# Image and text token fusion with attention and a routed expert feed-forward

A Trainium2 kernel in raw Bass, and a series of changes to it. Each change is traced through the code, then its result is given.

Eight batch items are first turned into attention output, normalised statistics and a top-one expert choice per token, and the rows are written to DRAM. `tables` then packs the tokens into blocks of 256 slots that share one expert, and the last phase walks these blocks in pairs, slot `r` being the block's parity. In it SP loads an expert's weights into `raw[r]`, ACT copies them to the rounded part `wh[r]`, DVE subtracts to get the remainder `wl[r]`, PE runs both matrix products in PSUM, and GpSimd gathers and scatters token rows. Each block raises `s_wh` and `s_wl` twice, once for the upper weights (columns `0:2 * FF`) and once for the lower ones, and waits on these counts together with `s_raw`, `s_y` and `s_hl` order the engines.

## The inputs

The reference program's inputs, by name, type and shape:

~~~text
x: float32 [8, 3, 84, 84]
x_txt: int32 [8, 128]
L0_tok_curve: int32 [256, 2]
L0_tok_proj_w: float32 [192, 3]
L0_tok_proj_b: float32 [192]
L0_txt_quantum_params: float32 [8000, 3, 6, 2]
L0_txt_post_w: float32 [192, 6]
L0_txt_post_b: float32 [192]
L0_attn_qkv_w: float32 [576, 192]
L0_attn_proj_w: float32 [192, 192]
L0_attn_proj_b: float32 [192]
L0_ffn_router_w: float32 [192, 8]
L0_ffn_wi: float32 [8, 192, 768]
L0_ffn_wo: float32 [8, 768, 192]
~~~

## The kernel

This version passes the check below. Parts that the changes do not touch are left out, as marked.

~~~python
from contextlib import ExitStack
import numpy as np
import concourse.bass as bass
from concourse import mybir
F32 = mybir.dt.float32
F32R = mybir.dt.float32r
BF16 = mybir.dt.bfloat16
I32 = mybir.dt.int32
U32 = mybir.dt.uint32
ALU = mybir.AluOpType
ACT = mybir.ActivationFunctionType
AX = mybir.AxisListType
P = 128
B = 8
NIMG, NTXT = 256, 128
NT = 3
TILES = B * NT
TOKENS = TILES * P
D = 192
G2 = 96
HD = 16
FF = 768
FC = FF // P
E = 8
BLK = 256
ST = BLK // P
NBLK = 20
LAST_MIN = (TILES * P // BLK - 1) // 2
NTILE = NBLK * ST
NQ = 6
LAYERS = 3
NPAR = LAYERS * NQ * 2
IMG = 84
CH = 3
VOCAB = 8000
NF = 11
NG = 12
ONE_IMG, ONE_TXT = 3, 10
RA = 3 * NG
RB0 = 64
RB = 3 * NF
RT = RB0 + RB
DL = D + E
C_D, C_RS, C_NM = D, D + E, D + E + 1
RW = D + E + 2
OUT_OF_BOUNDS = 1 << 20
LN_EPS = 1e-5
DEN_EPS = 1e-6
SCALE = HD ** -0.5
PI = 3.1415925
MAGIC = 1.5 * 2.0 ** 23
TWO_PI_HI = 6.28125
TWO_PI_LO = 2 * np.pi - 6.28125
W_COLS = FF + FF + FC * D
PAULI = {"X": (1, 0), "Z": (0, 1), "Y": (1, 1)}
def ap(base, offset, dims):
    return bass.AP(tensor=base.tensor, offset=base.offset + offset, ap=[list(base.ap[0])] + [list(d) for d in dims])
def x5_terms():
    terms = []
    for s1 in "XZY":
        for s5 in "XYZ":
            for s0 in "ZXY":
                (f0, g0), (f1, g1), (f5, g5) = PAULI[s0], PAULI[s1], PAULI[s5]
                x0, z0, x1, z1, w = f0 ^ f5, g1 ^ g5, f0 ^ f1 ^ f5, g0 ^ g1 ^ g5, g0 ^ g5
                ys = [s0, s1, s5].count("Y")
                xz = x0 * z0 + x1 * z1 + f1 * w + f5 * w
                sign = 1 if (ys - xz) % 4 == 0 else -1
                terms.append((x0 * 8 + z0 * 4 + x1 * 2 + z1, f1 * 4 + f5 * 2 + w, sign))
    return terms
# ... lines 70 to 88 left out
class Chain:
    def __init__(self, engine, sem):
        self.engine, self.sem, self.n = engine, sem, 0
    def step(self, ins):
        self.n += 1
        ins.then_inc(self.sem, 1)
        return self.n
    def wait(self, n=None):
        self.engine.wait_ge(self.sem, self.n if n is None else n)
    def link(self, ins):
        self.step(ins)
        self.wait()
def fusion_kernel(nc, pixels, curve, txt_ids, qparams, wf, qkv_wT, proj_w, proj_wT, proj_b, router_w, wi, wo, out):
    out_rows = out.rearrange("b n d -> (b n) d")
    rows = nc.dram_tensor("rows", (TOKENS, RW), F32, kind="Internal").ap()
    ctx = ExitStack()
    with ctx:
        def sb(name, shape, dt=F32):
            return ctx.enter_context(nc.sbuf_tensor(name, shape, dt))
        def sem(name):
            return ctx.enter_context(nc.semaphore(name))
        bank = [ctx.enter_context(nc.psum_tensor(f"bank{i}", [P, 512], F32)) for i in range(8)]
# ... lines 111 to 203 left out
        cnt = sb("cnt", [P, E])
        cnt_i = sb("cnt_i", [P, E], I32)
        blk_end = sb("blk_end", [P, E])
        first_tile = sb("first_tile", [P, E])
        r_i = sb("r_i", [P, NT], I32)
        lo_i = sb("lo_i", [P, NT], I32)
        hi_i = sb("hi_i", [P, NT], I32)
        lo_f = sb("lo_f", [P, TILES])
        tile_f = sb("tile_f", [P, TILES])
        lane_f = sb("lane_f", [P, NTILE])
        fill_f = sb("fill_f", [P, NTILE])
        cnt_j = sb("cnt_j", [P, E], I32)
        ones_e = sb("ones_e", [P, E])
        hi_f = sb("hi_f", [P, TILES])
        oh_all = sb("oh_all", [P, TILES, E], BF16)
        oh_lo = sb("oh_lo", [P, TILES, P], BF16)
        oh_hi = sb("oh_hi", [P, TILES, 3, NTILE], BF16)
        tl = sb("tl", [P, TILES, E])
        gidf = sb("gidf", [P, NTILE])
        sidf = sb("sidf", [P, NTILE])
        gid = sb("gid", [P, NTILE], I32)
        sid = sb("sid", [P, NTILE], I32)
        be = sb("be", [1, NBLK, E])
        bef = sb("bef", [1, NBLK])
        blk_expert = sb("blk_expert", [1, NBLK], I32)
        n_last = sb("n_last", [1, 1], I32)
        last_pair = sb("last_pair", [1, 1], I32)
        raw = [sb(f"raw{i}", [P, W_COLS]) for i in range(2)]
        wh = [sb(f"wh{i}", [P, W_COLS], F32R) for i in range(2)]
        wl = [sb(f"wl{i}", [P, W_COLS], F32R) for i in range(2)]
        gr = [sb(f"gr{i}", [P, ST], I32) for i in range(2)]
        sr = [sb(f"sr{i}", [P, ST], I32) for i in range(2)]
        hs = [sb(f"hs{i}", [P, ST, RW]) for i in range(2)]
        xn = [sb(f"xn{i}", [P, ST, 256]) for i in range(2)]
        xh = [sb(f"xh{i}", [P, 2 * BLK], F32R) for i in range(2)]
        xl = [sb(f"xl{i}", [P, BLK], F32R) for i in range(2)]
        hh = [sb(f"hh{i}", [P, FC, BLK], F32R) for i in range(2)]
        hl = [sb(f"hl{i}", [P, FC, BLK], F32R) for i in range(2)]
        ed = [sb(f"ed{i}", [P, ST, E]) for i in range(2)]
# ... lines 243 to 290 left out
        s_sd2 = sem("s_sd2")
        s_oh = sem("s_oh")
        s_rk = sem("s_rk")
        s_slot = sem("s_slot")
        s_lo = sem("s_lo")
        s_ohlo = sem("s_ohlo")
        s_rows = [sem(f"s_rows{i}") for i in range(2)]
        s_cnt = sem("s_cnt")
        s_ohhi = sem("s_ohhi")
        s_inv = sem("s_inv")
        s_tab = sem("s_tab")
        s_raw = [sem(f"s_raw{i}") for i in range(2)]
        s_wh = sem("s_wh")
        s_wl = sem("s_wl")
        s_gidx = sem("s_gidx")
        s_issue = sem("s_issue")
        s_sidx = sem("s_sidx")
        s_hs = [sem(f"s_hs{i}") for i in range(2)]
        s_res = sem("s_res")
        s_xn = sem("s_xn")
        s_x = sem("s_x")
        s_xh = sem("s_xh")
        s_xl = sem("s_xl")
        s_u = sem("s_u")
        s_hh = sem("s_hh")
        s_hl = sem("s_hl")
        s_y = sem("s_y")
        s_exp = sem("s_exp")
        s_pr = sem("s_pr")
        s_yr = sem("s_yr")
        s_fin = [sem(f"s_fin{i}") for i in range(2)]
        def pairs(engine, body, last):
            for r in range(2):
                body(0, r, first=True)
            with engine.Fori(1, last) as j:
                for r in range(2):
                    body(j, r)
            for r in range(2):
                body(last, r, tail=True)
        block_ = ctx.enter_context(nc.Block())
        K0, K1, MM, Q0, Q1, D0, D1, HB = bank
        HT = (HB, D0, D1)
        PP, YY, UU = bank[0], bank[7], bank[1:7]
        @block_.sync
        def _(sp):
            sp.dma_start(crv[:, :, :], curve.rearrange("(n p) c -> p n c", p=P)).then_inc(s_small, 16)
            sp.dma_start(ids[:, :], txt_ids).then_inc(s_small, 16)
            sp.dma_start(wfs[:, :, :], wf.rearrange("(g p) j -> p g j", g=2)).then_inc(s_wload, 16)
            sp.dma_start(ir[:, :, D:DL], router_w.rearrange("(g p) e -> p g e", g=2)).then_inc(s_wload, 16)
            sp.dma_start(pb[:, :], proj_b).then_inc(s_wload, 16)
            sp.dma_start(wq_in[:, :, :], qkv_wT.rearrange("(g p) d -> p g d", g=2)).then_inc(s_wload, 16)
            sp.dma_start(pw[:, :, :], proj_w.rearrange("(g p) d -> p g d", g=2)).then_inc(s_wload, 16)
            sp.dma_start(pr[:, :, 0:D], proj_wT.rearrange("(g p) d -> p g d", g=2)).then_inc(s_wload, 16)
            def load_weights(e, r):
                sp.dma_start(raw[r][:, 0:FF], wi[bass.ds(e, 1), 0:P, :]).then_inc(s_raw[r], 16)
                sp.dma_start(raw[r][0:64, FF:2 * FF], wi[bass.ds(e, 1), P:D, :]).then_inc(s_raw[r], 16)
                sp.dma_start(raw[r][64:P, FF:2 * FF], wi[bass.ds(e, 1), P:D, :]).then_inc(s_raw[r], 16)
                sp.dma_start(raw[r][:, 2 * FF:W_COLS].rearrange("p (c d) -> p c d", c=FC),
                             wo[bass.ds(e, 1), :, :].rearrange("o (c p) d -> (o p) c d", p=P))\
                  .then_inc(s_raw[r], 16)
            for b in range(B):
                sp.wait_ge(s_slot, b + 1)
                sp.dma_start(rows[b * NT * P:(b + 1) * NT * P, :].rearrange("(t p) d -> p t d", p=P),
                             row[b % 2][:, :, :]).then_inc(s_rows[b % 2], 16)
            def block(j, r, first=False):
                if not first:
                    sp.wait_ge(s_wh, 2 * (2 * j + r) - 2)
                    sp.wait_ge(s_wl, 2 * (2 * j + r) - 2)
                e = sp.value_load(blk_expert[0:1, bass.ds(2 * j + r, 1)], min_val=0, max_val=E - 1)
                load_weights(e, r)
            sp.wait_ge(s_tab, 1)
            end = sp.value_load(last_pair[0:1, 0:1], min_val=0, max_val=NBLK // 2 - 1 - LAST_MIN) + LAST_MIN
            for r in range(2):
                block(0, r, True)
            with sp.Fori(1, end + 1) as j:
                for r in range(2):
                    block(j, r)
        @block_.gpsimd
        def _(pool):
            ch = Chain(pool, s_pool)
            g = nc.gpsimd
            pool.wait_ge(s_small, 32)
            for b in range(B):
                g.indirect_dma_start(out=prm[:, b, :], out_offset=None, in_=qparams,
                                     in_offset=bass.IndirectOffsetOnAxis(ap=ids[:, b:b + 1].bitcast(U32), axis=0),
                                     bounds_check=VOCAB - 1, oob_is_err=False).then_inc(s_prm, 16)
            pool.wait_ge(s_pixid, 1)
            for n in range(2):
                g.indirect_dma_start(out=pixg[:, n, :], out_offset=None, in_=pixels,
                                     in_offset=bass.IndirectOffsetOnAxis(ap=pix_id[:, n:n + 1].bitcast(U32), axis=0),
                                     bounds_check=IMG * IMG - 1, oob_is_err=False).then_inc(s_pix[n], 16)
            g.memset(ones_mean[:, :], 1.0 / D).then_inc(s_const, 1)
# ... lines 383 to 392 left out
            g.memset(ap(one_hot_row[:, :], NF, [[NG, 3]]), 1.0).then_inc(s_const, 1)
            g.affine_select(out=ident[:, :], in_=ident[:, :], compare_op=ALU.not_equal, fill=1.0, base=0,
                            pattern=[[-1, P]], channel_multiplier=1).then_inc(s_const, 1)
            g.affine_select(out=ir[:, :, 0:D], in_=ir[:, :, 0:D], compare_op=ALU.not_equal, fill=1.0, base=0,
                            pattern=[[G2, 2], [-1, D]], channel_multiplier=1).then_inc(s_const, 1)
            g.affine_select(out=tri[:, :], in_=tri[:, :], compare_op=ALU.is_ge, fill=0.0, base=0,
# ... lines 399 to 404 left out
            g.affine_select(out=ksum_sel[:, :], in_=ksum_sel[:, :], compare_op=ALU.is_ge, fill=0.0, base=-NF,
                            pattern=[[0, G2]], channel_multiplier=1).then_inc(s_const, 1)
            for j, first in enumerate((2 * NG, RB0 + 2 * NF)):
                g.affine_select(out=lo_rows[:, j:j + 1], in_=lo_rows[:, j:j + 1], compare_op=ALU.is_ge, fill=0.0,
                                base=-first, pattern=[[0, 1]], channel_multiplier=1).then_inc(s_const, 1)
            g.iota(iota_lane[:, :], pattern=[[1, P]], base=0, channel_multiplier=0,
                   allow_small_or_imprecise_dtypes=True).then_inc(s_const, 1)
            g.iota(iota_p[:, :], pattern=[[0, 1]], base=0, channel_multiplier=1,
                   allow_small_or_imprecise_dtypes=True).then_inc(s_const, 1)
            g.iota(iota_t[:, :], pattern=[[1, TILES]], base=0, channel_multiplier=0,
                   allow_small_or_imprecise_dtypes=True).then_inc(s_const, 1)
            g.iota(iota_blk[:, :, :], pattern=[[1, NBLK], [0, E]], base=0, channel_multiplier=0,
                   allow_small_or_imprecise_dtypes=True).then_inc(s_const, 1)
            g.iota(expert_key[:, :, :], pattern=[[0, NT], [-1, E]], base=E, channel_multiplier=0,
# ... lines 419 to 421 left out
            def th(a, layer):
                return a[:, :, :].rearrange("p t (l q r) -> p t l q r", l=LAYERS, r=2)[:, :, layer, :, 0]
            def ph(a, layer):
                return a[:, :, :].rearrange("p t (l q r) -> p t l q r", l=LAYERS, r=2)[:, :, layer, :, 1]
            def mul(o, a, b_):
                return g.tensor_tensor(o, a, b_, ALU.mult)
            def F(j, c, n=1):
                v = fz[:, :, j:j + n, c]
                return v
            def N(j, n=1):
                return fn[:, :, j:j + n, 3]
# ... lines 433 to 514 left out
            for b in range(B):
                pool.wait_ge(s_lo, b + 1)
                for t in range(NT):
                    n = b * NT + t
                    g.tensor_scalar(oh_lo[:, n, :], iota_lane[:, :], lo_f[:, n:n + 1], None, ALU.is_equal)\
                     .then_inc(s_ohlo, 1)
            def gather(j, r, first=False):
                b = 2 * j + r
                if not first:
                    pool.wait_ge(s_xn, 4 * b - 4)
                    pool.wait_ge(s_exp, 2 * b - 2)
                    pool.wait_ge(s_res, b - 1)
                g.tensor_copy(gr[r][:, :], gid[:, bass.ds(ST * b, ST)]).then_inc(s_gidx, 1)
                pool.wait_ge(s_gidx, b + 1)
                pool.sem_inc(s_issue, 1)
                for s_ in range(ST):
                    g.indirect_dma_start(out=hs[r][:, s_, :], out_offset=None, in_=rows,
                                         in_offset=bass.IndirectOffsetOnAxis(
                                             ap=gr[r][:, s_:s_ + 1].bitcast(U32), axis=0),
                                         bounds_check=TOKENS - 1, oob_is_err=False).then_inc(s_hs[r], 16)
            def scatter(j, r, first=False):
                b = 2 * j + r
                if not first:
                    pool.wait_ge(s_fin[r], 16 * ST * j)
                g.tensor_copy(sr[r][:, :], sid[:, bass.ds(ST * b, ST)]).then_inc(s_sidx, 1)
                pool.wait_ge(s_sidx, b + 1)
                pool.wait_ge(s_yr, ST * b + ST)
                pool.sem_inc(s_issue, 1)
                for s_ in range(ST):
                    g.indirect_dma_start(out=out_rows,
# ... lines 545 to 547 left out
                                         oob_is_err=False).then_inc(s_fin[r], 16)
            def block(j, r, first=False, tail=False):
                if not tail:
                    gather(j + 1, r)
                scatter(j, r, first)
            pool.wait_ge(s_tab, 1)
            for r in range(2):
                pool.wait_ge(s_rows[r], 16 * B // 2)
            last = pool.value_load(last_pair[0:1, 0:1], min_val=0, max_val=NBLK // 2 - 1 - LAST_MIN) + LAST_MIN
            gather(0, 0, True)
            gather(0, 1, True)
# ... lines 559 to 562 left out
        def _(act):
            a = nc.scalar
            ch = Chain(act, s_act)
            act.wait_ge(s_constv, 2)
            act.wait_ge(s_red, 1)
            ch.step(a.activation(kk[:, :, :], prm[:, :, :], ACT.Abs))
            a.activation(sn[:, :, :], prm[:, :, :], ACT.Sin).then_inc(s_trig, 1)
            ch.wait()
            a.activation(cs[:, :, :], kk[:, :, :], ACT.Sin, bias=half_pi[:, :], scale=-1.0).then_inc(s_trig, 1)
            act.wait_ge(s_var, 1)
            a.activation(rstd[:, :, :], var[:, :, :], ACT.Sqrt, bias=eps_tile[:, :]).then_inc(s_sd, 1)
            def front(b):
                r = b % 2
                act.wait_ge(s_t, b + 1)
                if b >= 2:
                    act.wait_ge(s_h, NT * (b - 1))
                a.activation(gtt[r][:, :], K0[0:RT, 0:NT * P], ACT.Copy).then_inc(s_gtt, 1)
            def h2(b):
                r = b % 2
                for t in range(NT):
                    n = b * NT + t
                    act.wait_ge(s_h, n + 1)
                    if t == 0 and b >= 2:
                        act.wait_ge(s_rows[r], 16 * (b // 2))
                    a.activation(row[r][:, t, 0:DL], HT[t][:, 0:DL], ACT.Copy).then_inc(s_hc, 1)
                act.wait_ge(s_v2, b + 1)
                a.activation(std[r][:, :], mv[:, :, 1], ACT.Sqrt, bias=eps_tile[:, :]).then_inc(s_sd2, 1)
            def m_copy(b):
                r = b % 2
                act.wait_ge(s_m, b + 1)
                a.activation(mb[r][:, :, :], MM[0:G2, 0:2 * DL].rearrange("p (g d) -> p g d", g=2), ACT.Copy)\
                 .then_inc(s_mc, 1)
            front(0)
            for b in range(B):
                if b + 1 < B:
                    front(b + 1)
                m_copy(b)
                act.wait_ge(s_z, b + 1)
                if b:
                    act.wait_ge(s_zt, 2 * b)
                a.activation(zx[:, :, :].rearrange("p t (k j) -> p (t k) j", j=HD),
                             ap(zr[b % 2][:, :, :, :], 0, [[1, NT * 2 * NQ], [0, HD]]), ACT.Copy).then_inc(s_zx, 1)
                h2(b)
            def prepare(j, r, b, opening=False):
                act.wait_ge(s_hs[r], 16 * ST * (j + 1))
                if not opening:
                    act.wait_ge(s_exp, ST * b - ST)
                    act.wait_ge(s_pr, b - 1)
                    act.wait_ge(s_yr, ST * b - ST)
                for s_ in range(ST):
                    a.activation(ed[r][:, s_, :], hs[r][:, s_, C_D:C_D + E], ACT.Exp,
                                 accum_out=sume[r][:, s_:s_ + 1]).then_inc(s_exp, 1)
                a.activation(res[r][:, :, :], hs[r][:, :, 0:D], ACT.Copy).then_inc(s_res, 1)
            def split(j, r, b, opening=False):
                act.wait_ge(s_x, b + 1)
                a.activation(xh[r][:, :], PP[:, :], ACT.Copy).then_inc(s_xh, 1)
                act.wait_ge(s_raw[r], 64 * (j + 1))
                if not opening:
                    act.wait_ge(s_y, b - 1)
                a.activation(wh[r][:, 0:2 * FF], raw[r][:, 0:2 * FF], ACT.Copy).then_inc(s_wh, 1)
            def block(j, r, first=False, tail=False):
                b = 2 * j + r
                opening = first and r == 0
                nxt = (j, 1) if r == 0 else (j + 1, 0)
                if not (tail and r == 1):
                    prepare(*nxt, b + 1, opening)
                for c in range(FC // 2):
                    act.wait_ge(s_u, 3 * b + c + 1)
                    if c == 0 and not first:
                        act.wait_ge(s_y, b - 1)
                    a.activation(hh[r][:, 2 * c:2 * c + 2, :],
                                 UU[3 * r + c][:, :].rearrange("p (c t) -> p c t", c=2), ACT.Relu).then_inc(s_hh, 1)
                    if c == 0:
                        a.activation(wh[r][:, 2 * FF:W_COLS], raw[r][:, 2 * FF:W_COLS], ACT.Copy).then_inc(s_wh, 1)
                if not (tail and r == 1):
                    split(*nxt, b + 1, opening)
            act.wait_ge(s_tab, 1)
            last = act.value_load(last_pair[0:1, 0:1], min_val=0, max_val=NBLK // 2 - 1 - LAST_MIN) + LAST_MIN
            prepare(0, 0, 0, True)
            split(0, 0, 0, True)
            pairs(act, block, last)
        @block_.vector
        def _(v):
            ch = Chain(v, s_dve)
            d = nc.vector
            def mul(o, a, b_):
                return d.tensor_tensor(o, a, b_, ALU.mult)
            d.memset(half_pi[:, :], float(np.pi / 2)).then_inc(s_constv, 1)
            d.memset(eps_tile[:, :], LN_EPS).then_inc(s_constv, 1)
            ch.step(d.memset(ones_bf[:, :], 1.0))
# ... lines 653 to 677 left out
            for gi in range(2):
                for c in range(3):
                    ch.step(d.tensor_tensor(wf_c[:, gi, c, 0:NF], wfs[:, gi, :], mean_w[:, 0:NF], ALU.subtract))
                    ch.step(d.tensor_copy(wf_b[:, gi, c, :], wfs[:, gi, :]))
                ch.step(d.tensor_tensor(ir[:, gi, D:DL], ir[:, gi, D:DL], mean_w[:, NF:NF + E], ALU.subtract))
            ch.wait()
            for gi in range(2):
                for c in range(3):
                    for col in (ONE_IMG, ONE_TXT):
                        ch.step(d.tensor_tensor(wf_b[:, gi, c, col:col + 1], wf_b[:, gi, c, col:col + 1],
                                                pb[:, gi:gi + 1], ALU.add))
                for o, first, n in ((0, 0, 4), (16, 4, 7)):
                    w_ = wf_c[:, gi, 0, first:first + n]
                    ch.step(mul(outer[:, gi, o:o + n * n].rearrange("p (j k) -> p j k", j=n),
                                ap(w_, 0, [[1, n], [0, n]]), ap(w_, 0, [[0, n], [1, n]])))
# ... lines 693 to 726 left out
            def th(a, layer):
                return a[:, :, :].rearrange("p t (l q r) -> p t l q r", l=LAYERS, r=2)[:, :, layer, :, 0]
            def ph(a, layer):
                return a[:, :, :].rearrange("p t (l q r) -> p t l q r", l=LAYERS, r=2)[:, :, layer, :, 1]
# ... lines 731 to 857 left out
            def back(b):
                r = b % 2
                v.wait_ge(s_den, b + 1)
                if b >= 2:
                    v.wait_ge(s_zt, 2 * (b - 1))
                d.reciprocal(zr[r][:, :, :, :].rearrange("p t g h -> p (t g h)"), HB[:, 0:NT * 2 * NQ])\
                 .then_inc(s_z, 1)
                for h in range(2):
                    v.wait_ge(s_zt, 2 * b + h + 1)
                    if b >= 2 and h == 0:
                        v.wait_ge(s_h, NT * (b - 1))
                    mul(zt[r][:, h, :], qt[r][0:G2, h, :], (D0, D1)[h][0:G2, 0:NT * P]).then_inc(s_qz, 1)
                for t in range(NT):
                    n = b * NT + t
                    v.wait_ge(s_hc, n + 1)
                    d.bn_stats(st6[:, t, :], row[r][:, t, 0:D]).then_inc(s_bn, 1)
                v.wait_ge(s_bn, NT * (b + 1))
                for t in range(NT):
                    ch.step(d.bn_aggr(mv[:, t, :], st6[:, t, :]))
                ch.wait()
                v.sem_inc(s_v2, 1)
            def route(b):
                r = b % 2
                rw_ = row[r]
                v.wait_ge(s_hc, NT * (b + 1))
                lg = rw_[:, :, D:DL]
                ch.step(d.tensor_reduce(out=mx[:, :], in_=lg, axis=AX.X, op=ALU.max))
                v.wait_ge(s_sd2, b + 1)
                ch.step(d.reciprocal(rw_[:, :, C_RS], std[r][:, :]))
                ch.wait()
                mxb = ap(mx[:, :], 0, [[1, NT], [0, E]])
                ch.link(d.tensor_tensor(ohf[:, :, :], lg, mxb, ALU.is_ge))
                ch.step(mul(ohf[:, :, :], ohf[:, :, :], expert_key[:, :, :]))
                ch.step(d.tensor_tensor(lg, lg, mxb, ALU.subtract))
                ch.wait()
                ch.step(mul(lg, lg, ap(rw_[:, :, C_RS:C_RS + 1], 0, [[RW, NT], [0, E]])))
                ch.link(d.tensor_reduce(out=key[:, :], in_=ohf[:, :, :], axis=AX.X, op=ALU.max))
                ch.link(d.tensor_tensor(ohf[:, :, :], expert_key[:, :, :], ap(key[:, :], 0, [[1, NT], [0, E]]),
                                        ALU.is_equal))
                if b:
                    v.wait_ge(s_rk, b)
                    ch.step(d.tensor_copy(before[:, 0, :], before[:, NT, :]))
                ch.step(d.tensor_copy(oh[:, :, :], ohf[:, :, :]))
                for t in range(NT):
                    ch.wait()
                    ch.step(d.tensor_tensor(before[:, t + 1, :], before[:, t, :], oh[:, t, :], ALU.add))
                ch.wait()
                v.sem_inc(s_oh, 1)
                ch.step(d.scalar_tensor_tensor(rw_[:, :, C_NM], mv[:, :, 0], -1.0, rw_[:, :, C_RS],
                                               ALU.mult, ALU.mult))
                ch.step(d.tensor_copy(oh_all[:, b * NT:(b + 1) * NT, :], oh[:, :, :]))
                v.wait_ge(s_rk, b + 1)
                cum = HB[:, 256:256 + NT * E].rearrange("p (t e) -> p t e", e=E)
                ch.link(mul(ohf[:, :, :], cum, ohf[:, :, :]))
                ch.link(d.tensor_reduce(out=rank[:, :], in_=ohf[:, :, :], axis=AX.X, op=ALU.add))
                ch.link(d.tensor_scalar(r_i[:, :], rank[:, :], -1.0, None, ALU.add))
                v.sem_inc(s_slot, 1)
                ch.step(d.tensor_scalar(lo_i[:, :], r_i[:, :], P - 1, None, ALU.bitwise_and))
                ch.step(d.tensor_scalar(hi_i[:, :], r_i[:, :], 7, None, ALU.arith_shift_right))
                ch.wait()
                ch.step(d.tensor_copy(hi_f[:, b * NT:(b + 1) * NT], hi_i[:, :]))
                d.tensor_copy(lo_f[:, b * NT:(b + 1) * NT], lo_i[:, :]).then_inc(s_lo, 1)
            def tables():
                v.wait_ge(s_cnt, 1)
                ch.link(d.tensor_scalar(cnt_i[:, :], HB[:, 384:384 + E], float(BLK - 1), None, ALU.add))
                ch.link(d.tensor_scalar(cnt_j[:, :], cnt_i[:, :], 8, None, ALU.arith_shift_right))
                ch.link(d.tensor_copy(cnt[:, :], cnt_j[:, :]))
                ch.link(d.tensor_tensor_scan(blk_end[:, :], ones_e[:, :], cnt[:, :], 0.0, ALU.mult, ALU.add))
                ch.step(d.tensor_tensor(be[:, :, :], iota_blk[:, :, :], ap(blk_end[0:1, :], 0, [[0, NBLK], [1, E]]),
                                        ALU.is_ge))
                ch.step(d.tensor_scalar(n_last[:, :], blk_end[0:1, E - 1:E], -1.0 - 2 * LAST_MIN, None, ALU.add))
                ch.link(d.tensor_tensor(first_tile[:, :], blk_end[:, :], cnt[:, :], ALU.subtract))
                ch.link(d.tensor_scalar(first_tile[:, :], first_tile[:, :], float(ST), None, ALU.mult))
                ch.link(mul(tl[:, :, :], oh_all[:, :, :], ap(first_tile[:, :], 0, [[0, TILES], [1, E]])))
                ch.link(d.tensor_reduce(out=tile_f[:, :], in_=tl[:, :, :], axis=AX.X, op=ALU.add))
                ch.link(d.tensor_tensor(tile_f[:, :], tile_f[:, :], hi_f[:, :], ALU.add))
                ch.link(d.tensor_tensor(oh_hi[:, :, 0, :], ap(iota_lane[:, :], 0, [[0, TILES], [1, NTILE]]),
                                        ap(tile_f[:, :], 0, [[1, TILES], [0, NTILE]]), ALU.is_equal))
                ch.step(d.tensor_scalar(oh_hi[:, :, 1, :], oh_hi[:, :, 0, :], iota_p[:, :], None, ALU.mult))
                ch.step(mul(oh_hi[:, :, 2, :], oh_hi[:, :, 0, :], ap(iota_t[:, :], 0, [[1, TILES], [0, NTILE]])))
                ch.wait()
                v.sem_inc(s_ohhi, 1)
                ch.link(d.tensor_reduce(out=bef[:, :], in_=be[:, :, :], axis=AX.X, op=ALU.add))
                ch.step(d.tensor_scalar(blk_expert[:, :], bef[:, :], float(E - 1), None, ALU.min))
                ch.step(d.tensor_scalar(last_pair[:, :], n_last[:, :], 1, None, ALU.arith_shift_right))
                v.wait_ge(s_inv, 1)
                filled, lane, tile = (Q0[:, k * NTILE:(k + 1) * NTILE] for k in range(3))
                ch.step(d.tensor_copy(lane_f[:, :], lane))
                ch.link(d.tensor_copy(fill_f[:, :], filled))
                ch.link(d.scalar_tensor_tensor(gidf[:, :], tile, float(P), lane_f[:, :], ALU.mult, ALU.add))
                ch.link(d.scalar_tensor_tensor(sidf[:, :], fill_f[:, :], -float(OUT_OF_BOUNDS), gidf[:, :],
                                               ALU.mult, ALU.add))
                ch.step(d.tensor_scalar(sid[:, :], sidf[:, :], float(OUT_OF_BOUNDS), None, ALU.add))
                ch.step(d.tensor_copy(gid[:, :], gidf[:, :]))
                ch.wait()
                v.sem_inc(s_tab, 1)
            front(0)
            for b in range(B):
                if b + 1 < B:
                    front(b + 1)
                back(b)
                route(b)
            tables()
            def prepare(j, r, b, opening=False):
                v.wait_ge(s_hs[r], 16 * ST * (j + 1))
                if not opening:
                    v.wait_ge(s_x, b - 1)
                for s_ in range(ST):
                    h_ = hs[r][:, s_, :]
                    rs, nm = h_[:, C_RS:C_RS + 1], h_[:, C_NM:C_NM + 1]
                    d.tensor_scalar(xn[r][:, s_, 0:P], h_[:, 0:P], rs, nm, ALU.mult, ALU.add).then_inc(s_xn, 1)
                    d.tensor_scalar(xn[r][:, s_, P:256].rearrange("p (a j) -> p a j", a=2),
                                    ap(h_, P, [[0, 2], [1, 64]]), rs, nm, ALU.mult, ALU.add).then_inc(s_xn, 1)
                v.wait_ge(s_exp, ST * b + ST)
                d.reciprocal(prob[r][:, :], sume[r][:, :]).then_inc(s_pr, 1)
            def split(j, r, b, opening=False):
                v.wait_ge(s_xh, b + 1)
                d.tensor_tensor(xl[r][:, :], PP[:, 0:BLK], xh[r][:, 0:BLK].bitcast(F32), ALU.subtract)\
                 .then_inc(s_xl, 1)
                d.tensor_tensor(xh[r][64:P, BLK:2 * BLK], PP[64:P, BLK:2 * BLK],
                                xh[r][64:P, BLK:2 * BLK].bitcast(F32), ALU.subtract).then_inc(s_xl, 1)
                v.wait_ge(s_wh, 2 * b + 1)
                if not opening:
                    v.wait_ge(s_y, b - 1)
                d.tensor_tensor(wl[r][:, 0:2 * FF], raw[r][:, 0:2 * FF], wh[r][:, 0:2 * FF].bitcast(F32),
                                ALU.subtract).then_inc(s_wl, 1)
            def block(j, r, first=False, tail=False):
                b = 2 * j + r
                opening = first and r == 0
                nxt = (j, 1) if r == 0 else (j + 1, 0)
                if not (tail and r == 1):
                    prepare(*nxt, b + 1, opening)
                for c in range(FC // 2):
                    v.wait_ge(s_hh, 3 * b + c + 1)
                    d.scalar_tensor_tensor(hl[r][:, 2 * c:2 * c + 2, :],
                                           UU[3 * r + c][:, :].rearrange("p (c t) -> p c t", c=2), 0.0,
                                           hh[r][:, 2 * c:2 * c + 2, :].bitcast(F32), ALU.max, ALU.subtract)\
                     .then_inc(s_hl, 1)
                    if c == 0:
                        v.wait_ge(s_wh, 2 * b + 2)
                        d.tensor_tensor(wl[r][:, 2 * FF:W_COLS], raw[r][:, 2 * FF:W_COLS],
                                        wh[r][:, 2 * FF:W_COLS].bitcast(F32), ALU.subtract).then_inc(s_wl, 1)
                if not (tail and r == 1):
                    split(*nxt, b + 1, opening)
                v.wait_ge(s_y, b + 1)
                v.wait_ge(s_res, b + 1)
                v.wait_ge(s_pr, b + 1)
                if not first:
                    v.wait_ge(s_fin[r], 16 * ST * j)
                for s_ in range(ST):
                    d.scalar_tensor_tensor(yr[r][:, s_, :], YY[:, s_ * 256:s_ * 256 + D], prob[r][:, s_:s_ + 1],
                                           res[r][:, s_, :], ALU.mult, ALU.add).then_inc(s_yr, 1)
            last = v.value_load(last_pair[0:1, 0:1], min_val=0, max_val=NBLK // 2 - 1 - LAST_MIN) + LAST_MIN
            prepare(0, 0, 0, True)
            split(0, 0, 0, True)
            pairs(v, block, last)
        @block_.tensor
        def _(pe):
            t_ = nc.tensor
            def mm(o, l, r_, start=True, stop=True):
                return t_.matmul(o, l, r_, start=start, stop=stop)
            pe.wait_ge(s_const, 14)
            pe.wait_ge(s_wload, 96)
# ... lines 1021 to 1044 left out
            def transpose(b):
                for t in range(NT):
                    last = t_.transpose(K0[0:RT, t * P:(t + 1) * P], sa[:, b, t, :], ident[:, :])
                last.then_inc(s_t, 1)
# ... lines 1049 to 1077 left out
            def back(b):
                r = b % 2
                pe.wait_ge(s_kvc, 2 * min(b + 2, B))
                for h in range(2):
                    last = mm(MM[0:G2, h * DL:(h + 1) * DL], kvm[r][:, h, :], pr[:, h, :])
                last.then_inc(s_m, 1)
                pe.wait_ge(s_qt, 2 * b + 2)
                if b:
                    pe.wait_ge(s_hc, NT * b)
                    pe.wait_ge(s_slot, b)
                for t in range(NT):
                    for h in range(2):
                        o = (2 * t + h) * NQ
                        last = mm(HB[:, o:o + NQ], qt[r][:, h, t * P:(t + 1) * P], dm[r][:, h, :])
                last.then_inc(s_den, 1)
                pe.wait_ge(s_zx, b + 1)
                for h in range(2):
                    for t in range(NT):
                        last = t_.transpose((D0, D1)[h][0:G2, t * P:(t + 1) * P],
                                            zx[:, t, h * G2:(h + 1) * G2], ident[:, :])
                    last.then_inc(s_zt, 1)
                pe.wait_ge(s_mc, b + 1)
                pe.wait_ge(s_qz, 2 * (b + 1))
                for t in range(NT):
                    s_ = slice(t * P, (t + 1) * P)
                    o = HT[t][:, 0:DL]
                    mm(o, gtt[r][RB0:RT, s_], wb[RB0:RT, :], True, False)
                    mm(o, zt[r][:, 0, s_], mb[r][:, 0, :], False, False)
                    mm(o, zt[r][:, 1, s_], mb[r][:, 1, :], False, True).then_inc(s_h, 1)
            def ranks(b):
                pe.wait_ge(s_oh, b + 1)
                pe.wait_ge(s_hc, NT * b + 1)
                o = HB[:, 256:256 + NT * E]
                mm(o, tri[:, :], oh[:, :, :].rearrange("p t e -> p (t e)"), True, False)
                mm(o, ones_bf[:, :], before[:, 0:NT, :].rearrange("p t e -> p (t e)"), False, True).then_inc(s_rk, 1)
# ... lines 1113 to 1127 left out
            def transpose_slots(r, b):
                pe.wait_ge(s_xn, 2 * ST * b + 2 * ST)
                for k in range(2):
                    for s_ in range(ST):
                        last = t_.transpose(PP[:, k * BLK + s_ * P:k * BLK + (s_ + 1) * P],
                                            xn[r][:, s_, k * P:(k + 1) * P], ident[:, :])
                last.then_inc(s_x, 1)
            def block(j, r, first=False, tail=False):
                b = 2 * j + r
                pe.wait_ge(s_xl, 2 * b + 2)
                pe.wait_ge(s_wh, 2 * b + 1)
                pe.wait_ge(s_wl, 2 * b + 1)
                for c in range(FC):
                    if c % 2 == 0 and not first:
                        pe.wait_ge(s_hl, 3 * b - 5 + c // 2)
                    o = UU[3 * r + c // 2][:, (c % 2) * BLK:(c % 2 + 1) * BLK]
                    s1, s2 = slice(c * P, (c + 1) * P), slice(FF + c * P, FF + (c + 1) * P)
                    mm(o, wh[r][:, s1], xh[r][:, 0:BLK], True, False)
                    mm(o, wh[r][:, s1], xl[r][:, :], False, False)
                    mm(o, wl[r][:, s1], xh[r][:, 0:BLK], False, False)
                    mm(o, wh[r][:, s2], xh[r][:, BLK:2 * BLK], False, False)
                    last = mm(o, wl[r][:, s2], xh[r][:, BLK:2 * BLK], False, True)
                    if c % 2:
                        last.then_inc(s_u, 1)
                if not (tail and r == 1):
                    transpose_slots(1 - r, b + 1)
                pe.wait_ge(s_wl, 2 * b + 2)
                if not (first and r == 0):
                    pe.wait_ge(s_yr, ST * b)
                for s_ in range(ST):
                    o = YY[:, s_ * 256:s_ * 256 + D]
                    t0 = slice(s_ * P, (s_ + 1) * P)
                    for c in range(FC):
                        if s_ == 0 and c % 2 == 0:
                            pe.wait_ge(s_hl, 3 * b + c // 2 + 1)
                        w_ = slice(2 * FF + c * D, 2 * FF + (c + 1) * D)
                        mm(o, hh[r][:, c, t0], wh[r][:, w_], c == 0, False)
                        mm(o, hh[r][:, c, t0], wl[r][:, w_], False, False)
                        last = mm(o, hl[r][:, c, t0], wh[r][:, w_], False, c == FC - 1)
                last.then_inc(s_y, 1)
            pe.wait_ge(s_tab, 1)
            last_ = pe.value_load(last_pair[0:1, 0:1], min_val=0, max_val=NBLK // 2 - 1 - LAST_MIN) + LAST_MIN
            transpose_slots(0, 0)
            pairs(pe, block, last_)
_OUT = (B, NT * P, D)
def kernel(x, x_txt, L0_tok_curve, L0_tok_proj_w, L0_tok_proj_b, L0_txt_quantum_params, L0_txt_post_w,
# ... lines 1174 to 1194 left out
    for name, a in layout.items():
        a = np.ascontiguousarray(a)
        arrays[f"{name}_dram"] = a
        args.append(nc.dram_tensor(f"{name}_dram", a.shape, mybir.dt.from_np(a.dtype), kind="ExternalInput").ap())
    args.append(nc.dram_tensor("out_dram", _OUT, F32, kind="ExternalOutput").ap())
    fusion_kernel(nc, *args)
    r = run_bass_kernel_spmd(nc, [arrays], core_ids=[0])
    return r.results[0]["out_dram"]
~~~

## The check

Each version is built for the chip and then run in the instruction-level simulator with its race detector on. The run must end, and the outputs must be finite and agree with the reference within bounds. A version can fail by a data race (a PSUM bank conflict among them), a semaphore race, a deadlock, NaN or inf, wrong values, a read of memory that it has not written, or a refusal by the build. The simulator fills memory that was never written with NaN and refuses most reads of bytes that still belong to an earlier tile.

## Change 1, to the kernel above

~~~diff
--- before.py
+++ after.py
@@ -227,6 +227,8 @@
         bef = sb("bef", [1, NBLK])
         blk_expert = sb("blk_expert", [1, NBLK], I32)
         n_last = sb("n_last", [1, 1], I32)
+        mark_act, mark_dve = sb("mark_act", [P, 4]), sb("mark_dve", [P, 4])
+        fresh = sb("fresh", [1, NBLK], I32)
         last_pair = sb("last_pair", [1, 1], I32)
         raw = [sb(f"raw{i}", [P, W_COLS]) for i in range(2)]
         wh = [sb(f"wh{i}", [P, W_COLS], F32R) for i in range(2)]
@@ -300,6 +302,7 @@
         s_inv = sem("s_inv")
         s_tab = sem("s_tab")
         s_raw = [sem(f"s_raw{i}") for i in range(2)]
+        s_load = sem("s_load")
         s_wh = sem("s_wh")
         s_wl = sem("s_wl")
         s_gidx = sem("s_gidx")
@@ -327,6 +330,16 @@
                     body(j, r)
             for r in range(2):
                 body(last, r, tail=True)
+        def is_fresh(engine, b):
+            return engine.value_load(fresh[0:1, bass.ds(b, 1)], min_val=0, max_val=1)
+        def where_fresh(engine, b, r, part, opening, split, mark, done):
+            if opening:
+                split()
+                return
+            with engine.If(is_fresh(engine, b)):
+                split()
+            with engine.Else():
+                mark(part, r).then_inc(done, 1)
         block_ = ctx.enter_context(nc.Block())
         K0, K1, MM, Q0, Q1, D0, D1, HB = bank
         HT = (HB, D0, D1)
@@ -353,11 +366,19 @@
                 sp.dma_start(rows[b * NT * P:(b + 1) * NT * P, :].rearrange("(t p) d -> p t d", p=P),
                              row[b % 2][:, :, :]).then_inc(s_rows[b % 2], 16)
             def block(j, r, first=False):
-                if not first:
-                    sp.wait_ge(s_wh, 2 * (2 * j + r) - 2)
-                    sp.wait_ge(s_wl, 2 * (2 * j + r) - 2)
-                e = sp.value_load(blk_expert[0:1, bass.ds(2 * j + r, 1)], min_val=0, max_val=E - 1)
-                load_weights(e, r)
+                b = 2 * j + r
+                e = sp.value_load(blk_expert[0:1, bass.ds(b, 1)], min_val=0, max_val=E - 1)
+                if first:
+                    load_weights(e, r)
+                    return
+                sp.wait_ge(s_wh, 2 * b - 2)
+                sp.sem_inc(s_load, 1)
+                sp.wait_ge(s_wl, 2 * b - 2)
+                sp.sem_inc(s_load, 1)
+                with sp.If(is_fresh(sp, b)):
+                    load_weights(e, r)
+                with sp.Else():
+                    sp.sem_inc(s_raw[r], 64)
             sp.wait_ge(s_tab, 1)
             end = sp.value_load(last_pair[0:1, 0:1], min_val=0, max_val=NBLK // 2 - 1 - LAST_MIN) + LAST_MIN
             for r in range(2):
@@ -603,6 +624,9 @@
                 a.activation(zx[:, :, :].rearrange("p t (k j) -> p (t k) j", j=HD),
                              ap(zr[b % 2][:, :, :, :], 0, [[1, NT * 2 * NQ], [0, HD]]), ACT.Copy).then_inc(s_zx, 1)
                 h2(b)
+            def mark(part, r):
+                c = 2 * r + part
+                return a.activation(mark_act[:, c:c + 1], half_pi[:, :], ACT.Copy)
             def prepare(j, r, b, opening=False):
                 act.wait_ge(s_hs[r], 16 * ST * (j + 1))
                 if not opening:
@@ -616,10 +640,12 @@
             def split(j, r, b, opening=False):
                 act.wait_ge(s_x, b + 1)
                 a.activation(xh[r][:, :], PP[:, :], ACT.Copy).then_inc(s_xh, 1)
-                act.wait_ge(s_raw[r], 64 * (j + 1))
-                if not opening:
-                    act.wait_ge(s_y, b - 1)
-                a.activation(wh[r][:, 0:2 * FF], raw[r][:, 0:2 * FF], ACT.Copy).then_inc(s_wh, 1)
+                def high_up():
+                    act.wait_ge(s_raw[r], 64 * (j + 1))
+                    if not opening:
+                        act.wait_ge(s_y, b - 1)
+                    a.activation(wh[r][:, 0:2 * FF], raw[r][:, 0:2 * FF], ACT.Copy).then_inc(s_wh, 1)
+                where_fresh(act, b, r, 0, opening, high_up, mark, s_wh)
             def block(j, r, first=False, tail=False):
                 b = 2 * j + r
                 opening = first and r == 0
@@ -633,7 +659,10 @@
                     a.activation(hh[r][:, 2 * c:2 * c + 2, :],
                                  UU[3 * r + c][:, :].rearrange("p (c t) -> p c t", c=2), ACT.Relu).then_inc(s_hh, 1)
                     if c == 0:
-                        a.activation(wh[r][:, 2 * FF:W_COLS], raw[r][:, 2 * FF:W_COLS], ACT.Copy).then_inc(s_wh, 1)
+                        def high_down():
+                            a.activation(wh[r][:, 2 * FF:W_COLS], raw[r][:, 2 * FF:W_COLS], ACT.Copy)\
+                             .then_inc(s_wh, 1)
+                        where_fresh(act, b, r, 1, first, high_down, mark, s_wh)
                 if not (tail and r == 1):
                     split(*nxt, b + 1, opening)
             act.wait_ge(s_tab, 1)
@@ -939,6 +968,7 @@
                 v.sem_inc(s_ohhi, 1)
                 ch.link(d.tensor_reduce(out=bef[:, :], in_=be[:, :, :], axis=AX.X, op=ALU.add))
                 ch.step(d.tensor_scalar(blk_expert[:, :], bef[:, :], float(E - 1), None, ALU.min))
+                ch.step(d.tensor_tensor(fresh[:, 2:], bef[:, 2:], bef[:, :NBLK - 2], ALU.not_equal))
                 ch.step(d.tensor_scalar(last_pair[:, :], n_last[:, :], 1, None, ALU.arith_shift_right))
                 v.wait_ge(s_inv, 1)
                 filled, lane, tile = (Q0[:, k * NTILE:(k + 1) * NTILE] for k in range(3))
@@ -958,6 +988,9 @@
                 back(b)
                 route(b)
             tables()
+            def mark(part, r):
+                c = 2 * r + part
+                return d.memset(mark_dve[:, c:c + 1], 0.0)
             def prepare(j, r, b, opening=False):
                 v.wait_ge(s_hs[r], 16 * ST * (j + 1))
                 if not opening:
@@ -976,11 +1009,13 @@
                  .then_inc(s_xl, 1)
                 d.tensor_tensor(xh[r][64:P, BLK:2 * BLK], PP[64:P, BLK:2 * BLK],
                                 xh[r][64:P, BLK:2 * BLK].bitcast(F32), ALU.subtract).then_inc(s_xl, 1)
-                v.wait_ge(s_wh, 2 * b + 1)
-                if not opening:
-                    v.wait_ge(s_y, b - 1)
-                d.tensor_tensor(wl[r][:, 0:2 * FF], raw[r][:, 0:2 * FF], wh[r][:, 0:2 * FF].bitcast(F32),
-                                ALU.subtract).then_inc(s_wl, 1)
+                def low_up():
+                    v.wait_ge(s_wh, 2 * b + 1)
+                    if not opening:
+                        v.wait_ge(s_y, b - 1)
+                    d.tensor_tensor(wl[r][:, 0:2 * FF], raw[r][:, 0:2 * FF], wh[r][:, 0:2 * FF].bitcast(F32),
+                                    ALU.subtract).then_inc(s_wl, 1)
+                where_fresh(v, b, r, 0, opening, low_up, mark, s_wl)
             def block(j, r, first=False, tail=False):
                 b = 2 * j + r
                 opening = first and r == 0
~~~

The change skips a block's weight load, the `wh` splits and the upper `wl` split when `fresh` says the slot's expert is unchanged, and keeps counts through `mark` or `sp.sem_inc`. Two things are to be checked: whether `s_raw[r]` counts only landed loads when `sp.sem_inc` and DMAs both raise it, and whether the unconditional lower `wl` split finds `raw` and `wh` intact on a skipped block.

A fresh block raises `s_raw[r]` by four DMAs of 16, a skipped one by `sp.sem_inc(s_raw[r], 64)`. From block 2 on, SP reaches either only past `sp.wait_ge(s_wh, 2 * b - 2)`, which needs both increments of block `b - 2`. If that block loaded, its `high_up` had waited for `64 * j`, so its DMAs had landed. If it was skipped, SP raised the 64 itself behind the same wait two blocks earlier. Blocks 0 and 1 always load. The count is `64 * j` at each branch, so a fresh block's wait for `64 * (j + 1)` needs its own four DMAs. Each `mark` is an engine instruction; the Trainium skill's PSUM page calls these queues strict FIFO with updates at completion, so no count runs ahead.

A zero in `fresh` means equal `bef`, hence one expert. On a skipped block SP leaves `raw[r]` and ACT leaves `wh[r]` alone. The next load into `raw[r]`, for `b + 2` at the earliest, waits for `s_wl` at `2 * b + 2`, which this lower split raises, and ACT rewrites `wh[r]` only after that load. DVE ended block `b - 2` by waiting for `s_y` at `b - 1`, so that block's matmuls had finished reading `wl[r]`.

Verdict: it passes the check.

Result: the version passed the check.

## Change 2, on top of change 1

~~~diff
--- before.py
+++ after.py
@@ -227,7 +227,6 @@
         bef = sb("bef", [1, NBLK])
         blk_expert = sb("blk_expert", [1, NBLK], I32)
         n_last = sb("n_last", [1, 1], I32)
-        mark_act, mark_dve = sb("mark_act", [P, 4]), sb("mark_dve", [P, 4])
         fresh = sb("fresh", [1, NBLK], I32)
         last_pair = sb("last_pair", [1, 1], I32)
         raw = [sb(f"raw{i}", [P, W_COLS]) for i in range(2)]
@@ -332,14 +331,14 @@
                 body(last, r, tail=True)
         def is_fresh(engine, b):
             return engine.value_load(fresh[0:1, bass.ds(b, 1)], min_val=0, max_val=1)
-        def where_fresh(engine, b, r, part, opening, split, mark, done):
+        def where_fresh(engine, b, opening, split, done):
             if opening:
                 split()
                 return
             with engine.If(is_fresh(engine, b)):
                 split()
             with engine.Else():
-                mark(part, r).then_inc(done, 1)
+                engine.sem_inc(done, 1)
         block_ = ctx.enter_context(nc.Block())
         K0, K1, MM, Q0, Q1, D0, D1, HB = bank
         HT = (HB, D0, D1)
@@ -624,9 +623,6 @@
                 a.activation(zx[:, :, :].rearrange("p t (k j) -> p (t k) j", j=HD),
                              ap(zr[b % 2][:, :, :, :], 0, [[1, NT * 2 * NQ], [0, HD]]), ACT.Copy).then_inc(s_zx, 1)
                 h2(b)
-            def mark(part, r):
-                c = 2 * r + part
-                return a.activation(mark_act[:, c:c + 1], half_pi[:, :], ACT.Copy)
             def prepare(j, r, b, opening=False):
                 act.wait_ge(s_hs[r], 16 * ST * (j + 1))
                 if not opening:
@@ -645,7 +641,7 @@
                     if not opening:
                         act.wait_ge(s_y, b - 1)
                     a.activation(wh[r][:, 0:2 * FF], raw[r][:, 0:2 * FF], ACT.Copy).then_inc(s_wh, 1)
-                where_fresh(act, b, r, 0, opening, high_up, mark, s_wh)
+                where_fresh(act, b, opening, high_up, s_wh)
             def block(j, r, first=False, tail=False):
                 b = 2 * j + r
                 opening = first and r == 0
@@ -662,7 +658,7 @@
                         def high_down():
                             a.activation(wh[r][:, 2 * FF:W_COLS], raw[r][:, 2 * FF:W_COLS], ACT.Copy)\
                              .then_inc(s_wh, 1)
-                        where_fresh(act, b, r, 1, first, high_down, mark, s_wh)
+                        where_fresh(act, b, first, high_down, s_wh)
                 if not (tail and r == 1):
                     split(*nxt, b + 1, opening)
             act.wait_ge(s_tab, 1)
@@ -988,9 +984,6 @@
                 back(b)
                 route(b)
             tables()
-            def mark(part, r):
-                c = 2 * r + part
-                return d.memset(mark_dve[:, c:c + 1], 0.0)
             def prepare(j, r, b, opening=False):
                 v.wait_ge(s_hs[r], 16 * ST * (j + 1))
                 if not opening:
@@ -1015,7 +1008,7 @@
                         v.wait_ge(s_y, b - 1)
                     d.tensor_tensor(wl[r][:, 0:2 * FF], raw[r][:, 0:2 * FF], wh[r][:, 0:2 * FF].bitcast(F32),
                                     ALU.subtract).then_inc(s_wl, 1)
-                where_fresh(v, b, r, 0, opening, low_up, mark, s_wl)
+                where_fresh(v, b, opening, low_up, s_wl)
             def block(j, r, first=False, tail=False):
                 b = 2 * j + r
                 opening = first and r == 0
@@ -1029,9 +1022,11 @@
                                            hh[r][:, 2 * c:2 * c + 2, :].bitcast(F32), ALU.max, ALU.subtract)\
                      .then_inc(s_hl, 1)
                     if c == 0:
-                        v.wait_ge(s_wh, 2 * b + 2)
-                        d.tensor_tensor(wl[r][:, 2 * FF:W_COLS], raw[r][:, 2 * FF:W_COLS],
-                                        wh[r][:, 2 * FF:W_COLS].bitcast(F32), ALU.subtract).then_inc(s_wl, 1)
+                        def low_down():
+                            v.wait_ge(s_wh, 2 * b + 2)
+                            d.tensor_tensor(wl[r][:, 2 * FF:W_COLS], raw[r][:, 2 * FF:W_COLS],
+                                            wh[r][:, 2 * FF:W_COLS].bitcast(F32), ALU.subtract).then_inc(s_wl, 1)
+                        where_fresh(v, b, first, low_down, s_wl)
                 if not (tail and r == 1):
                     split(*nxt, b + 1, opening)
                 v.wait_ge(s_y, b + 1)
~~~

The change replaces the `mark` instructions with `engine.sem_inc` on the skipped path and makes the lower `wl` split conditional as well. Two things are to be checked: whether every `s_wh` and `s_wl` count still implies that the earlier split instructions on that engine have completed, and whether `wl[r]` and `wh[r]` hold the right expert's lower half when `low_down` is skipped.

An expert with more than 512 tokens fills three blocks in a row; call the third `b`. It is skipped, while `b - 1` is split. The lower ACTIVATE of `b - 1`, 1152 columns, brings `s_wh` to `2b` when it completes. The next increment is `engine.sem_inc(done, 1)` in `split` of `b`. The Trainium skill's PSUM page says the sequencer waits only for earlier instructions to be dispatched. Between the two, ACT waits on `s_u` and `s_x`, which PE raises before it needs the lower weights of `b - 1`.

So `sem_inc` can lift `s_wh` from `2b - 1` to `2b` with that copy still running. SP, at block `b + 1`, waits in `sp.wait_ge(s_wh, 2 * b - 2)` for just that `2b`, and either update may satisfy it: a semaphore race. DVE's `low_down` of `b - 1` waits for `2b` too and may subtract an unfinished `wh`. `s_wl` has the same fault, but SP waits on `s_wh` first.

The contents on a skipped block are right: SP, ACT and DVE read one flag, and equal `bef` keeps the expert. The counts alone break the version.

Verdict: it fails with a semaphore race.

Result: the version failed with a semaphore race.

~~~text
SemaphoreRace: Activation (I-1043) increments semaphore 159:s_wh from 8 to 9 and is not ordered after SP (I-204)'s wait for it >= 8, which can be met by Activation (I-1006) (incremented it to 8) and also by this update: on hardware the wait may pass after either.
~~~

## Change 3, on top of change 1

~~~diff
--- before.py
+++ after.py
@@ -640,12 +640,10 @@
             def split(j, r, b, opening=False):
                 act.wait_ge(s_x, b + 1)
                 a.activation(xh[r][:, :], PP[:, :], ACT.Copy).then_inc(s_xh, 1)
-                def high_up():
-                    act.wait_ge(s_raw[r], 64 * (j + 1))
-                    if not opening:
-                        act.wait_ge(s_y, b - 1)
-                    a.activation(wh[r][:, 0:2 * FF], raw[r][:, 0:2 * FF], ACT.Copy).then_inc(s_wh, 1)
-                where_fresh(act, b, r, 0, opening, high_up, mark, s_wh)
+                act.wait_ge(s_raw[r], 64 * (j + 1))
+                if not opening:
+                    act.wait_ge(s_y, b - 1)
+                a.activation(wh[r][:, 0:2 * FF], raw[r][:, 0:2 * FF], ACT.Copy).then_inc(s_wh, 1)
             def block(j, r, first=False, tail=False):
                 b = 2 * j + r
                 opening = first and r == 0
@@ -1029,9 +1027,11 @@
                                            hh[r][:, 2 * c:2 * c + 2, :].bitcast(F32), ALU.max, ALU.subtract)\
                      .then_inc(s_hl, 1)
                     if c == 0:
-                        v.wait_ge(s_wh, 2 * b + 2)
-                        d.tensor_tensor(wl[r][:, 2 * FF:W_COLS], raw[r][:, 2 * FF:W_COLS],
-                                        wh[r][:, 2 * FF:W_COLS].bitcast(F32), ALU.subtract).then_inc(s_wl, 1)
+                        def low_down():
+                            v.wait_ge(s_wh, 2 * b + 2)
+                            d.tensor_tensor(wl[r][:, 2 * FF:W_COLS], raw[r][:, 2 * FF:W_COLS],
+                                            wh[r][:, 2 * FF:W_COLS].bitcast(F32), ALU.subtract).then_inc(s_wl, 1)
+                        where_fresh(v, b, r, 1, first, low_down, mark, s_wl)
                 if not (tail and r == 1):
                     split(*nxt, b + 1, opening)
                 v.wait_ge(s_y, b + 1)
@@ -1186,6 +1186,7 @@
                         last.then_inc(s_u, 1)
                 if not (tail and r == 1):
                     transpose_slots(1 - r, b + 1)
+                pe.wait_ge(s_wh, 2 * b + 2)
                 pe.wait_ge(s_wl, 2 * b + 2)
                 if not (first and r == 0):
                     pe.wait_ge(s_yr, ST * b)
~~~

The change makes the upper `wh` split unconditional, makes the lower `wl` split conditional through `mark`, and adds a tensor-engine wait on `s_wh`. Two things are to be checked: whether the repeated write of `wh[r]` is ordered against loads into `raw[r]` and all readers of `wh[r]`, and whether the waits on `s_wh` and `s_wl` cover the lower halves when `low_down` is skipped.

ACT now runs `act.wait_ge(s_raw[r], 64 * (j + 1))` on every block. On a skipped one SP supplies the 64 by `sp.sem_inc`, behind waits showing that block `b - 2` was split or marked, so earlier loads have landed and no DMA is writing `raw[r]`. The next load there, for `b + 2` at the earliest, needs `s_wh` at `2 * b + 2`, behind this copy in ACT's strict FIFO queue. The write to `wh[r]` follows `act.wait_ge(s_y, b - 1)`: the matmuls of `b - 2` are done, and they had themselves waited for DVE's `s_wl` counts of that block, so DVE's reads are over too. PE's upper products wait for `s_wh` at `2 * b + 1`. The copy writes the same expert's values again.

With `low_down` skipped, DVE's `mark` brings `s_wl` to `2 * b + 2` without looking at `s_wh`. PE therefore has its own `pe.wait_ge(s_wh, 2 * b + 2)` beside the one on `s_wl`. On a fresh block the two counts follow the lower copy and the lower subtraction. On a skipped block both lower halves stay as block `b - 2` used them, and equal `bef` makes that the right expert.

Verdict: it passes the check.

Result: the version passed the check.

## Change 4, to the kernel above

~~~diff
--- before.py
+++ after.py
@@ -227,6 +227,7 @@
         bef = sb("bef", [1, NBLK])
         blk_expert = sb("blk_expert", [1, NBLK], I32)
         n_last = sb("n_last", [1, 1], I32)
+        fresh = sb("fresh", [1, NBLK], I32)
         last_pair = sb("last_pair", [1, 1], I32)
         raw = [sb(f"raw{i}", [P, W_COLS]) for i in range(2)]
         wh = [sb(f"wh{i}", [P, W_COLS], F32R) for i in range(2)]
@@ -327,6 +328,16 @@
                     body(j, r)
             for r in range(2):
                 body(last, r, tail=True)
+        def is_fresh(engine, b):
+            return engine.value_load(fresh[0:1, bass.ds(b, 1)], min_val=0, max_val=1)
+        def where_fresh(engine, b, opening, split, done):
+            if opening:
+                split()
+                return
+            with engine.If(is_fresh(engine, b)):
+                split()
+            with engine.Else():
+                engine.sem_inc(done, 1)
         block_ = ctx.enter_context(nc.Block())
         K0, K1, MM, Q0, Q1, D0, D1, HB = bank
         HT = (HB, D0, D1)
@@ -939,6 +950,7 @@
                 v.sem_inc(s_ohhi, 1)
                 ch.link(d.tensor_reduce(out=bef[:, :], in_=be[:, :, :], axis=AX.X, op=ALU.add))
                 ch.step(d.tensor_scalar(blk_expert[:, :], bef[:, :], float(E - 1), None, ALU.min))
+                ch.step(d.tensor_tensor(fresh[:, 2:], bef[:, 2:], bef[:, :NBLK - 2], ALU.not_equal))
                 ch.step(d.tensor_scalar(last_pair[:, :], n_last[:, :], 1, None, ALU.arith_shift_right))
                 v.wait_ge(s_inv, 1)
                 filled, lane, tile = (Q0[:, k * NTILE:(k + 1) * NTILE] for k in range(3))
@@ -976,11 +988,13 @@
                  .then_inc(s_xl, 1)
                 d.tensor_tensor(xh[r][64:P, BLK:2 * BLK], PP[64:P, BLK:2 * BLK],
                                 xh[r][64:P, BLK:2 * BLK].bitcast(F32), ALU.subtract).then_inc(s_xl, 1)
-                v.wait_ge(s_wh, 2 * b + 1)
-                if not opening:
-                    v.wait_ge(s_y, b - 1)
-                d.tensor_tensor(wl[r][:, 0:2 * FF], raw[r][:, 0:2 * FF], wh[r][:, 0:2 * FF].bitcast(F32),
-                                ALU.subtract).then_inc(s_wl, 1)
+                def low_up():
+                    v.wait_ge(s_wh, 2 * b + 1)
+                    if not opening:
+                        v.wait_ge(s_y, b - 1)
+                    d.tensor_tensor(wl[r][:, 0:2 * FF], raw[r][:, 0:2 * FF], wh[r][:, 0:2 * FF].bitcast(F32),
+                                    ALU.subtract).then_inc(s_wl, 1)
+                where_fresh(v, b, opening, low_up, s_wl)
             def block(j, r, first=False, tail=False):
                 b = 2 * j + r
                 opening = first and r == 0
@@ -994,9 +1008,11 @@
                                            hh[r][:, 2 * c:2 * c + 2, :].bitcast(F32), ALU.max, ALU.subtract)\
                      .then_inc(s_hl, 1)
                     if c == 0:
-                        v.wait_ge(s_wh, 2 * b + 2)
-                        d.tensor_tensor(wl[r][:, 2 * FF:W_COLS], raw[r][:, 2 * FF:W_COLS],
-                                        wh[r][:, 2 * FF:W_COLS].bitcast(F32), ALU.subtract).then_inc(s_wl, 1)
+                        def low_down():
+                            v.wait_ge(s_wh, 2 * b + 2)
+                            d.tensor_tensor(wl[r][:, 2 * FF:W_COLS], raw[r][:, 2 * FF:W_COLS],
+                                            wh[r][:, 2 * FF:W_COLS].bitcast(F32), ALU.subtract).then_inc(s_wl, 1)
+                        where_fresh(v, b, first, low_down, s_wl)
                 if not (tail and r == 1):
                     split(*nxt, b + 1, opening)
                 v.wait_ge(s_y, b + 1)
~~~

The change keeps every weight load and `wh` split but skips both `wl` splits where `fresh` is zero, raising `s_wl` with `engine.sem_inc`. Two things are to be checked: whether `s_wl` reaching `2 * b + 2` still implies that the lower `wh[r]` copy is complete before the matmuls read it, and whether each `s_wl` count still follows completion of the earlier vector splits.

PE reads the lower columns of `wh[r]` after `pe.wait_ge(s_wl, 2 * b + 2)`; its wait on `s_wh` asks for `2 * b + 1`, the upper copy, and its first `s_hl` wait of the lower products, for `3 * b + 1`, needs only the `hh` copy that ACT issues before the lower one. The link to the lower copy was DVE's `v.wait_ge(s_wh, 2 * b + 2)`, now inside `low_down`. On a skipped block `sem_inc` raises `s_wl` without it, while ACT still rewrites the lower columns: an unordered read and write.

A fault comes before that one. Let `b` be the third block in a row of one expert: `b` is skipped and `b - 1` is split. The lower `tensor_tensor` of `b - 1` brings `s_wl` to `2b` on completion; `split` of `b`, still inside DVE's block `b - 1`, then issues `engine.sem_inc(done, 1)`. By the Trainium skill's PSUM page the sequencer does not wait for the subtraction to complete. The waits between, on `s_hh` and `s_xh`, depend on PE work ahead of its lower products. So `s_wl` can go from `2b - 1` to `2b` early. SP's `s_wl` wait for block `b + 1` asks for `2b`, may pass on either update, and would then load over the `raw` slot DVE is reading: a semaphore race.

Verdict: it fails with a semaphore race.

Result: the version failed with a semaphore race.

~~~text
SemaphoreRace: DVE (I-2121) increments semaphore 159:s_wl from 8 to 9 and is not ordered after SP (I-3397)'s wait for it >= 8, which can be met by DVE (I-2083) (incremented it to 8) and also by this update: on hardware the wait may pass after either.
~~~

## Change 5, on top of change 3

~~~diff
--- before.py
+++ after.py
@@ -640,10 +640,12 @@
             def split(j, r, b, opening=False):
                 act.wait_ge(s_x, b + 1)
                 a.activation(xh[r][:, :], PP[:, :], ACT.Copy).then_inc(s_xh, 1)
-                act.wait_ge(s_raw[r], 64 * (j + 1))
-                if not opening:
-                    act.wait_ge(s_y, b - 1)
-                a.activation(wh[r][:, 0:2 * FF], raw[r][:, 0:2 * FF], ACT.Copy).then_inc(s_wh, 1)
+                def high_up():
+                    act.wait_ge(s_raw[r], 64 * (j + 1))
+                    if not opening:
+                        act.wait_ge(s_y, b - 1)
+                    a.activation(wh[r][:, 0:2 * FF], raw[r][:, 0:2 * FF], ACT.Copy).then_inc(s_wh, 1)
+                where_fresh(act, b, r, 0, opening, high_up, mark, s_wh)
             def block(j, r, first=False, tail=False):
                 b = 2 * j + r
                 opening = first and r == 0
@@ -1007,13 +1009,11 @@
                  .then_inc(s_xl, 1)
                 d.tensor_tensor(xh[r][64:P, BLK:2 * BLK], PP[64:P, BLK:2 * BLK],
                                 xh[r][64:P, BLK:2 * BLK].bitcast(F32), ALU.subtract).then_inc(s_xl, 1)
-                def low_up():
-                    v.wait_ge(s_wh, 2 * b + 1)
-                    if not opening:
-                        v.wait_ge(s_y, b - 1)
-                    d.tensor_tensor(wl[r][:, 0:2 * FF], raw[r][:, 0:2 * FF], wh[r][:, 0:2 * FF].bitcast(F32),
-                                    ALU.subtract).then_inc(s_wl, 1)
-                where_fresh(v, b, r, 0, opening, low_up, mark, s_wl)
+                v.wait_ge(s_wh, 2 * b + 1)
+                if not opening:
+                    v.wait_ge(s_y, b - 1)
+                d.tensor_tensor(wl[r][:, 0:2 * FF], raw[r][:, 0:2 * FF], wh[r][:, 0:2 * FF].bitcast(F32),
+                                ALU.subtract).then_inc(s_wl, 1)
             def block(j, r, first=False, tail=False):
                 b = 2 * j + r
                 opening = first and r == 0
~~~

The change makes the upper `wh` split conditional again through `mark` and makes the upper `wl` split unconditional. Two things are to be checked: whether the upper `wl` split on a skipped block reads `raw[r]` and `wh[r]` of the same expert with no load in flight, and whether its write of `wl[r]` is ordered between the matmuls of block `b - 2` and those of block `b`.

On a skipped block DVE waits for `s_wh` at `2 * b + 1`, which ACT's `mark` raises, then subtracts `wh[r][:, 0:2 * FF]` from `raw[r][:, 0:2 * FF]`. Both were last written for the latest block of slot `r` that loaded. Every skip since then had equal `bef`, so the expert is the same. That block's `high_up` waited for all 64 counts of its load and ran ahead of the `mark` in ACT's strict FIFO queue, so the load has landed. SP issues none for `b`. Its next load into `raw[r]`, for `b + 2` at the earliest, waits for `s_wl` at `2 * b + 2`, past this split, and ACT rewrites `wh[r]` only after that load.

The write to `wl[r]` stands behind `v.wait_ge(s_y, b - 1)`. `s_y` is raised by the last matmul of a block, and matmuls complete in program order, so all of block `b - 2` has read its weights. Block `b - 1` reads the other slot. PE starts block `b` behind `pe.wait_ge(s_wl, 2 * b + 1)`, the increment of this very instruction. The lower halves keep PE's two waits at `2 * b + 2`.

Verdict: it passes the check.

Result: the version passed the check.
